# A change to a kernel

A Trainium2 kernel in raw Bass. Each change is traced through the code before it is run; then its result is given, and at the end why.

## The inputs

The reference program's inputs, by name, type and shape:

~~~text
x: float32 [8, 64, 256]
ctx_1024: float32 [8, 256, 256]
mask_Bx1xSxS2_ff1: float32 [8, 1, 64, 256]
L0_xattn_qkv_w: float32 [768, 256]
L0_xattn_qkv_b: float32 [768]
L0_xattn_sa_out_w: float32 [256, 256]
L0_xattn_sa_out_b: float32 [256]
L0_xattn_in_proj_w: float32 [768, 256]
L0_xattn_in_proj_b: float32 [768]
L0_xattn_mha_out_w: float32 [256, 256]
L0_xattn_mha_out_b: float32 [256]
L0_xattn_lin1_w: float32 [1024, 256]
L0_xattn_lin1_b: float32 [1024]
L0_xattn_lin2_w: float32 [256, 1024]
L0_xattn_lin2_b: float32 [256]
L0_xattn_ln1_g: float32 [256]
L0_xattn_ln1_b: float32 [256]
L0_xattn_ln2_g: float32 [256]
L0_xattn_ln2_b: float32 [256]
L0_xattn_ln3_g: float32 [256]
L0_xattn_ln3_b: float32 [256]
L0_attn_Wq: float32 [256, 256]
L0_attn_Wk: float32 [256, 256]
L0_attn_Wv: float32 [256, 512]
L0_attn_Wg: float32 [256, 512]
L0_attn_Wo: float32 [512, 256]
L0_attn_gn_weight: float32 [128]
L0_ffn_W1: float32 [256, 1024]
L0_ffn_b1: float32 [1024]
L0_ffn_W2: float32 [1024, 256]
L0_ffn_b2: float32 [256]
L0_ffn_ln_gamma: float32 [256]
L0_ffn_ln_beta: float32 [256]
L0_ffn_Wr: float32 [256, 8]
L0_ffn_br: float32 [8]
L1_xattn_Wq: float32 [16, 256, 16]
L1_xattn_bq: float32 [16, 16]
L1_xattn_Wk: float32 [16, 256, 16]
L1_xattn_bk: float32 [16, 16]
L1_xattn_Wv: float32 [16, 256, 16]
L1_xattn_bv: float32 [16, 16]
L1_xattn_Wo: float32 [256, 256]
L1_xattn_bo: float32 [256]
L1_attn_Wq: float32 [1024, 256]
L1_attn_Wk: float32 [1024, 256]
L1_attn_Wv: float32 [1024, 256]
L1_attn_Wo: float32 [256, 1024]
L1_attn_rel_emb: float32 [32, 16]
L1_ffn_gate_w: float32 [12, 256]
L1_ffn_expert_bias: float32 [12]
L1_ffn_w1: float32 [8, 512, 256]
L1_ffn_w2: float32 [8, 256, 512]
~~~

## The kernel

This version passes the check below. Parts that the changes do not touch are left out, as marked.

~~~python
from contextlib import ExitStack
import numpy as np
import concourse.bass as bass
from concourse import mybir
F32 = mybir.dt.float32
F32R = mybir.dt.float32r
BF16 = mybir.dt.bfloat16
U16 = mybir.dt.uint16
I32 = mybir.dt.int32
U32 = mybir.dt.uint32
ALU = mybir.AluOpType
ACT = mybir.ActivationFunctionType
AX = mybir.AxisListType
P = 128
NB, SQ, SK, D = 8, 64, 256, 256
T = NB * SQ
NT = T // P
NH = 2
# ... lines 19 to 29 left out
COL_AT = {n: sum(COL_N[m] for m in COLS[:i]) for i, n in enumerate(COLS)}
# ... lines 31 to 34 left out
ROW_AT = {n: sum(ROW_N[m] for m in ROWS[:i]) for i, n in enumerate(ROWS)}
# ... lines 36 to 38 left out
def job_order():
# ... lines 40 to 42 left out
    def search(n=1):
        for _ in range(n):
            s, summing = divmod(parts[0], 2)
            parts[0] += 1
            out.append(("tot" if summing else "cnt", s))
    def attention(p, n_s, steps):
        if p == "d":
            out.extend([("dK", 0), ("dV", 0)])
        for i in range(NB + 1):
            for s in range(n_s):
                if i < NB:
                    out.append((p + "S", i, s))
                if i > 0:
                    out.append((p + "PT", i - 1, s))
                if i < NB and s < 2:
                    search(steps)
            if i + 1 < NB:
                out.extend([(p + "K", i + 1), (p + "V", i + 1)])
            if i < NB and long_batch(i):
                search(steps)
            if i > 0:
                out.append((p + "O", i - 1))
            if i < NB and long_batch(i):
                search(steps)
    for n in ("aT0", "av", "aso", "aT1", "aq"):
        out.extend([(n, h) for h in H])
        if n == "aso":
            out.extend([("aK", 0), ("aV", 0)])
# ... lines 71 to 74 left out
    for n in ("amo", "aT2"):
        out.extend([(n, h) for h in H])
        search()
    for h in H:
        out.extend([("af1", 0, h, f) for f in range(4)])
        if h == 0:
            search()
    for h in H:
        out.extend([("af2", 0, h)])
        search()
# ... lines 85 to 96 stand in the diff
        if t > 0:
            out.extend([("bO", t - 1, 0), ("bO", t - 1, 1)])
        if t < NT:
            search()
    out.extend([("bOT", t) for t in range(NT)])
    search()
    out.extend([("bwo", h) for h in H])
    search()
    out.extend([("cT", h) for h in H])
    search()
    for h in H:
        for f in range(4):
            out.append(("c1", 0, h, f))
            search()
        if h == 0:
            for n in ("cT2", "cr"):
                out.extend([(n, g) for g in H])
                search()
    out.extend([("c2", 0, h) for h in H])
    out.extend([("c1", 1, h, f) for h in H for f in range(4)])
    out.extend([("c2", 1, h) for h in H])
    out.extend([("dT", h) for h in H])
    out.extend([("dq", h) for h in H])
    attention("d", 4, 0)
    out.extend([("dmo", h) for h in H])
    def project(n, h, chunks):
        out.extend([(n, h, c) for c in chunks])
    def per_tile(n, t):
        out.extend([(n, t, i) for i in range(2)])
    def scores(t):
        out.extend([("eS", t, bp, hp) for bp in range(2) for hp in range(2)])
    out.append(("eT", 0))
    project("eq", 0, range(4))
    out.append(("eT", 1))
# ... lines 131 to 146 left out
    out.append(("ewo", 0))
# ... lines 148 to 150 left out
    out.append(("ewo", 1))
    per_tile("eO", 3)
    out.extend([("fT", 0), ("fg", 0)])
    out.extend([("f1", 0, f) for f in range(4)])
    out.extend([("fT", 1), ("fg", 1)])
    for e in range(NE + 1):
        if 0 < e < NE:
            out.extend([("f1", e, f) for f in range(4)])
        if e > 0:
            out.extend([("f2", e - 1, h) for h in H])
# ... lines 161 to 165 left out
def _build(nc, A, out, ctx):
# ... lines 167 to 169 left out
    def S(name):
        if name not in sems:
            sems[name] = ctx.enter_context(nc.semaphore(name))
        return sems[name]
# ... lines 174 to 187 left out
    with ExitStack() as earlier:
        FV, FK, BIG, RB, RC, CTX, KQV = region(earlier, "", F32)
    FVr, FKr, BIGr, RBr, RCr, CTXr, KQVr = region(ctx, "_r", F32R)
    X = sb("X", [P, NT, D])
    Z = sb("Z", [P, NT, D])
    Y = sb("Y", [P, NT, D])
    FT = sb("FT", [P, 2, T])
    RA = sb("RA", [P, 7168])
    PR = sb("PR", [P, 4, 512])
    PT = sb("PT", [P, 4, 512])
# ... lines 198 to 201 left out
    rot = sb("rot", [P, 2, SQ])
    decay = sb("decay", [P, 4, SQ])
# ... lines 204 to 209 left out
    st = sb("st", [P, NT, 6])
    mv = sb("mv", [P, NT, 2])
    lnv = sb("lnv", [P, NT])
    rstd = sb("rstd", [P, NT])
# ... lines 214 to 217 left out
    ms = sb("ms", [P, NT, 4])
# ... lines 219 to 243 left out
    def part(region, at, *shape):
        n = int(np.prod(shape))
        v = region[:, at:at + n]
        if len(shape) == 2:
            v = v.rearrange("p (a b) -> p a b", a=shape[0])
        if len(shape) == 3:
            v = v.rearrange("p (a b c) -> p a b c", a=shape[0], b=shape[1])
        return v
    KT = KQV[:, 0:1024].rearrange("p (b c n) -> p b c n", b=2, c=2)
    VB = KQV[:, 1024:2048].rearrange("p (b c n) -> p b c n", b=2, c=2)
    QD = KQV[:, 2048:4096].rearrange("p (b c h n) -> p b c h n", b=2, c=2, h=8)
# ... lines 255 to 261 stand in the diff
    c_w2 = [part(RC, 2048, 8, 256), part(RC, 6144, 8, 256)]
    d_wq, d_wk, d_wv, d_wo = (part(RA, 512 * i, 2, 256) for i in range(4))
    d_mask = part(RB, 0, NB, SK)
    e_raw = [RC[:, 2048 * i:2048 * i + 2048] for i in range(4)]
    ctx_r = CTXr[:].rearrange("p k n -> p (k n)")
    e_high = [BIGr[:, 6144:8192], RBr[:, 2624:4672], ctx_r[:, 0:2048], RBr[:, 0:2048]]
    e_low = [RCr[:, 2048 * i:2048 * i + 2048] for i in range(4)]
    e_wq, e_wk, e_wv = ([w.rearrange("p (k n) -> p k n", k=2) for w in (e_high[i], e_low[i])] for i in range(3))
    e_wo = [w.rearrange("p (k n) -> p k n", k=8) for w in (e_high[3], e_low[3])]
    x_split = [FVr[:], FKr[:]]
    e_out = [part(BIGr, 0, 8, HT), part(BIGr, 2048, 8, HT)]
    e_bias = part(RB, 2048, 8, SQ)
    e_causal = part(RB, 2560, SQ)
# ... lines 275 to 279 left out
    f_act = [part(RC, 4096 + 2048 * i, 4, T) for i in range(2)]
    a_hid = part(BIG, 0, 8, T)
    b_v, b_g = part(BIG, 0, NT, 512), part(BIG, 2048, NT, 512)
    b_sq = part(KQV, 2048, NT, 512)
    b_o, b_ot = part(RA, 2048, NT, 512), part(RA, 4608, 4, T)
    c_hid = [part(BIG, 0, 8, T), part(BIG, 4096, 8, T)]
    e_q = [part(BIG, 0, 8, HT), part(CTX[:].rearrange("p k n -> p (k n)"), 2048, 8, HT)]
    e_k = [part(BIG, 2048, 8, HT), part(RA, 0, 8, HT)]
    e_v = part(BIG, 4096, 2, 1024)
    f_hid = [[part(BIGr, 4096 * i + 2048 * j, 4, T) for j in range(2)] for i in range(2)]
    inv_diag = {"a": FK[:].rearrange("p k n -> p (k n)").rearrange("p (a j n) -> p a j n", a=2, j=4),
# ... lines 291 to 294 left out
    w_size = [PT[:].rearrange("p a n -> p (a n)"), PR[:].rearrange("p a n -> p (a n)")]
# ... lines 296 to 302 left out
    def over(ap, n):
        return ap.unsqueeze(1).to_broadcast([ap.shape[0], n, ap.shape[1]])
# ... lines 305 to 314 left out
    def taken(name):
        return free[JOBS[name][0]]
    def finished(eng, name):
        b, u = JOBS[name]
        eng.wait_ge(full[b], u + 1)
        return psum[:, b, :]
# ... lines 321 to 324 left out
    tiles = [slice(2 * h, 2 * h + 2) for h in range(NH)]
    @block.sync
    def _(sp):
        def load(dst, name, src=None):
            sp.dma_start(dst, A[name] if src is None else src).then_inc(S("ld_" + name), 16)
        for t in range(NT):
            sp.dma_start(X[:, t, :], A["x"][t * P:(t + 1) * P, :]).then_inc(S(f"ld_x{t // 2}"), 16)
        load(ident[:], "ident")
        load(cols[:], "cols")
        load(a_wv, "v_w")
        load(rows[:], "rows", A["rows"].to_broadcast([P, NROW]))
        load(a_so, "so_w")
        load(a_wk, "k_w")
        load(a_wcv, "cv_w")
        load(CTX[:, :, 0:SK], "ctx0", A["ctx"][:, :, 0:SK])
        load(c_w1[0], "ffn_w1")
        load(c_w2[0], "ffn_w2")
        load(kwant[:], "kwant")
        load(a_wq, "q_w")
        load(CTX[:, :, SK:], "ctx", A["ctx"][:, :, SK:])
        load(hmask[:], "hmask")
        load(a_mo, "mo_w")
# ... lines 347 to 355 stand in the diff
        load(rot[:], "rot")
        load(decay[:], "decay")
        load(Wr[:], "Wr")
        load(gw[:], "gw")
        load(iota12[:], "iota12")
        finished(sp, ("af2", 0, 1))
        load(d_wq, "xq_w")
# ... lines 363 to 368 stand in the diff
        load(e_bias, "rbias")
        load(e_causal, "causal")
        finished(sp, ("c2", 1, 1))
        for i, name in enumerate(("eq_w", "ek_w", "ev_w", "eo_w")):
            load(e_raw[i], name, A[name].rearrange("p k n -> p (k n)"))
        for e in range(NE):
            if e >= 2:
                sp.wait_ge(S("f_w_low"), e - 1)
            sp.dma_start(f_raw[e % 2], A["fw"][e]).then_inc(S(f"ld_f{e % 2}"), 16)
        for h in range(NH):
            written(sp, ("f2", NE - 1, h))
            for t in (2 * h, 2 * h + 1):
                sp.dma_start(out[t * P:(t + 1) * P, :], X[:, t, :]).then_inc(S("stored"), 16)
        sp.wait_ge(S("stored"), 16 * NT)
    @block.tensor
    def _(pe):
        parts = [0]
        def loaded(*names):
            for n in names:
                pe.wait_ge(S("ld_" + n), 16)
# ... lines 389 to 411 left out
        def split_matmul(dst, lhs, rhs, first=True, last=True):
            for n, (a, b) in enumerate(PASSES):
                ins = pe.matmul(dst, lhs(a), rhs(b), start=(first and n == 0), stop=(last and n == 2))
            return ins
        def search():
            s, summing = divmod(parts[0], 2)
            parts[0] += 1
            if not summing:
                ps = claim(pe, ("cnt", s))
                for q in range(1, 4):
                    pe.wait_ge(S("smask_ready"), 3 * s + q)
                    for i in range(16):
                        ins = pe.matmul(ps[:, q:q + 1], smask[:, q, i * P:(i + 1) * P], onesb[:],
                                        start=(i == 0), stop=(i == 15))
                ins.then_inc(filled(("cnt", s)), 1)
            else:
                ps = claim(pe, ("tot", s))
                written(pe, ("cnt", s))
                pe.matmul(ps[:, 0:8], onesf[:], cnt[:], start=True, stop=True).then_inc(filled(("tot", s)), 1)
# ... lines 431 to 439 left out
        def attention(p, wk, wv, n_s, steps):
# ... lines 441 to 455 left out
            def p_transpose(b, s):
# ... lines 457 to 463 left out
                ins.then_inc(filled((p + "PT", b, s)), 1)
            if p == "d":
                keys_values(p, wk, wv, 0)
            for i in range(NB + 1):
# ... lines 468 to 487 left out
                if i > 0:
                    for s in range(n_s):
                        written(pe, (p + "PT", i - 1, s))
# ... lines 491 to 500 left out
        loaded("ident", "v_w")
        pe.wait_ge(S("ones_ready"), 2)
        for h in range(NH):
            pe.wait_ge(S("a_z0"), h + 1)
            to_fm("aT0", h, Z)
# ... lines 506 to 508 left out
        loaded("so_w")
        for h in range(NH):
            written(pe, ("av", h))
            tm(("aso", h), FV, h, a_so, 2)
        loaded("k_w", "cv_w", "ctx0")
        keys_values("a", a_wk, a_wcv, 0)
        for h in range(NH):
            pe.wait_ge(S("a_z1"), h + 1)
            to_fm("aT1", h, Z)
        search()
        loaded("q_w")
# ... lines 520 to 523 left out
        loaded("ctx")
        attention("a", a_wk, a_wcv, 2, 1)
        search()
        loaded("mo_w")
# ... lines 528 to 531 left out
        for h in range(NH):
            pe.wait_ge(S("a_z2"), h + 1)
            to_fm("aT2", h, Z)
        search()
        loaded("lin1_w", "lin2_w")
        for h in range(NH):
            written(pe, ("aT2", h))
            for f in range(4):
                ffn_in(("af1", 0, h, f), a_l1, h)
            if h == 0:
                search()
        for h in range(NH):
            ffn_out("af1", "af2", 0, h, 4, a_hid, a_l2)
            search()
        for h in range(NH):
# ... lines 547 to 556 stand in the diff
        for t in range(NT):
            for n, w in (("bv", b_wv), ("bg", b_wg)):
                ps = claim(pe, (n, t))
# ... lines 560 to 566 stand in the diff
                    pe.wait_ge(S("b_qk"), 2 * (t // 2 + 1))
                for hp in range(2):
                    claim(pe, ("bS", t, hp))
                for bp, c in ((0, 0), (0, 1), (1, 0), (1, 1)):
                    tok = slice(t * P + bp * 64, t * P + bp * 64 + 64)
                    for hp in range(2):
                        ps = bank(("bS", t, hp)).rearrange("p (c n) -> p c n", n=SQ)
                        ins = pe.matmul(ps[bp * 64:bp * 64 + 64, c, :], FK[hp * 64:hp * 64 + 64, c, tok],
                                        FV[hp * 64:hp * 64 + 64, c, tok], start=True, stop=True)
                        if (bp, c) == (1, 1):
                            ins.then_inc(filled(("bS", t, hp)), 1)
            if t > 0:
                for hp in range(2):
                    written(pe, ("bS", t - 1, hp))
                written(pe, ("bv", t - 1))
                for bp in range(2):
                    claim(pe, ("bO", t - 1, bp))
                for hd in range(4):
                    for bp in range(2):
                        at = slice(bp * 64, bp * 64 + 64)
                        ps = bank(("bO", t - 1, bp))
                        ins = pe.matmul(ps[at, hd * P:(hd + 1) * P], PR[at, t - 1, hd * SQ:(hd + 1) * SQ],
# ... lines 589 to 591 left out
            if t < NT:
                search()
        for t in range(NT):
# ... lines 595 to 600 left out
        loaded("ro_w")
# ... lines 602 to 606 left out
        for h in range(NH):
            pe.wait_ge(S("c_z"), h + 1)
            to_fm("cT", h, Z)
        search()
        loaded("Wr", "ffn_w1", "ffn_w2")
        for h in range(NH):
# ... lines 613 to 616 left out
            if h == 0:
                for g in range(NH):
                    pe.wait_ge(S("c_y"), g + 1)
                    to_fm("cT2", g, Y)
                search()
                for g in range(NH):
                    written(pe, ("cT2", g))
                    tm(("cr", g), FV, g, Wr, 2, 8)
# ... lines 625 to 690 left out
        def turned(t):
# ... lines 692 to 793 left out
    def _(act):
# ... lines 795 to 807 left out
        def copy_fm(name, dst, bias=None, scale=1.0, func=ACT.Identity):
            ps = finished(act, name).rearrange("p (c n) -> p c n", c=2)
            if bias is None:
                act.activation(dst, ps, ACT.Copy, scale=scale).then_inc(taken(name), 1)
# ... lines 812 to 814 left out
            ins.then_inc(taken(name), 1)
        def search():
            s = steps_done[0]
            steps_done[0] += 1
            act.wait_ge(S("cand_ready"), s + 1)
            act.activation(smask[:, 0, :], KEY[:, 0, :], ACT.Sign, bias=nbias[:], accum_out=signs[:])\
               .then_inc(S("signs_ready"), 1)
# ... lines 822 to 832 left out
        def attention(p, n_s, kb):
            if p == "d":
                keys_values(p, kb, n_s, 0)
            for b in range(NB):
                for s in range(n_s):
# ... lines 838 to 855 left out
                    ins.then_inc(taken(("aS", b, s)) if p == "a" else S("d_p"), 1)
# ... lines 857 to 868 left out
        for h in range(NH):
            copy_fm(("av", h), FV[:, :, half[h]], bias2("v_b"))
# ... lines 871 to 883 left out
        for h in range(NH):
            for f in range(4):
                copy_fm(("af1", 0, h, f), a_hid[:, 2 * f:2 * f + 2, half[h]], bias2("lin1_b", 2 * f), func=ACT.Relu)
        search()
        norm(0)
        norm(0)
        norm(1)
# ... lines 891 to 904 stand in the diff
        def root(t):
            act.wait_ge(S("b_ms"), t + 1)
            link(act.activation(ms[:, t, :], ms[:, t, :], ACT.Ln, bias=eps[:], scale=1.0 / 128))
            act.activation(ms[:, t, :], ms[:, t, :], ACT.Exp, scale=-0.5).then_inc(S("b_rms"), 1)
        for t in range(NT):
            for bp in range(2):
                at = slice(bp * 64, bp * 64 + 64)
                ps = finished(act, ("bO", t, bp))
                act.activation(b_sq[at, t, :], ps[at, :], ACT.Square)
                act.activation(b_o[at, t, :], ps[at, :], ACT.Copy).then_inc(taken(("bO", t, bp)), 1)
            if t > 0:
                root(t - 1)
        root(NT - 1)
        for t in range(NT):
            ps = finished(act, ("bOT", t)).rearrange("p (c n) -> p c n", c=4)
            act.activation(b_ot[:, :, t * P:(t + 1) * P], ps, ACT.Copy).then_inc(taken(("bOT", t)), 1)
# ... lines 921 to 932 left out
        for h in range(NH):
# ... lines 934 to 937 left out
            if h == 0:
                for g in range(NH):
                    copy_fm(("cT2", g), FV[:, :, half[g]])
# ... lines 941 to 954 left out
        def high_stream(h):
            ps = finished(act, ("eT", h)).rearrange("p (c n) -> p c n", c=2)
            act.activation(x_split[0][:, :, half[h]], ps, ACT.Copy).then_inc(S("e_x_high"), 1)
# ... lines 958 to 963 left out
        def e_values(t):
            for n in range(2):
                ps = finished(act, ("ev", t, n))
                act.activation(e_v[:, t % 2, n * 512:(n + 1) * 512], ps, ACT.Copy).then_inc(taken(("ev", t, n)), 1)
# ... lines 968 to 971 left out
        def outputs(t):
            if t >= 2:
                finished(act, ("ewo", 0))
            for bp in range(2):
                ps = finished(act, ("eO", t, bp)).rearrange("p (c n) -> p c n", c=8)
                at = (t % 2) * P + bp * SQ
                act.activation(e_out[0][:, :, at:at + SQ], ps, ACT.Copy).then_inc(S("e_out_high"), 1)
        def gate_input(h):
            ps = finished(act, ("fT", h)).rearrange("p (c n) -> p c n", c=2)
            act.activation(FT[:, :, half[h]], ps, ACT.Copy)
            act.activation(x_split[0][:, :, half[h]], ps, ACT.Copy).then_inc(taken(("fT", h)), 1)
# ... lines 983 to 1009 left out
        for e in range(NE):
            for f in range(4):
# ... lines 1012 to 1015 left out
                act.activation(f_act[e % 2][:, f, :], ps, ACT.Silu).then_inc(taken(("f1", e, f)), 1)
# ... lines 1017 to 1020 left out
    def _(dve):
# ... lines 1022 to 1037 left out
        def normalise(h, src, dst, n, signal, gain=None, shift=None):
# ... lines 1039 to 1058 left out
        def add_norm(name, h, signal, gain, shift):
# ... lines 1060 to 1062 left out
            dve.tensor_tensor(y, ps, y, ALU.add).then_inc(taken(job), 1)
# ... lines 1064 to 1096 left out
        def next_bit(s):
# ... lines 1098 to 1101 left out
            else:
                ins.then_inc(taken(("tot", s)), 1)
# ... lines 1104 to 1108 left out
            else:
                dve.scalar_tensor_tensor(out=nbias[:], in0=fewer[:, 0:1], scalar=-bit(s), in1=nnext[:],
                                         op0=ALU.mult, op1=ALU.add).then_inc(S("cand_ready"), 1)
        def last_high(s):
            tot = bank(("tot", s))[:, 0:8]
            dve.tensor_tensor(totals[:], tot, fewer[:], ALU.mult).then_inc(taken(("tot", s)), 1)
            written(dve, ("tot", s))
            link(dve.tensor_tensor(base[:], base[:], totals[:], ALU.max))
        def accept(s):
            if s < NSTEP1:
                tot = bank(("tot", s))[:, 0:8]
                dve.tensor_tensor(totals[:], tot, fewer[:], ALU.mult).then_inc(taken(("tot", s)), 1)
# ... lines 1121 to 1158 left out
        def search():
            s, summing = divmod(parts[0], 2)
            parts[0] += 1
            if not summing:
                dve.wait_ge(S("signs_ready"), s + 1)
                dve.tensor_scalar(cnt[:, 0:1], signs[:], -0.5, LIN * D / P / 2, ALU.mult, ALU.add)
                ps = finished(dve, ("cnt", s))
                dve.tensor_copy(cnt[:, 1:4], ps[:, 1:4]).then_inc(taken(("cnt", s)), 1)
                return
            finished(dve, ("tot", s))
            next_bit(s)
            if s == NSTEP1 - 1:
                last_high(s)
            if s + 1 < N_SEARCH:
                compare(s + 1)
# ... lines 1174 to 1182 left out
        def perturb(src, size, dst, spare, q, signal=None):
# ... lines 1184 to 1193 left out
        def perturb_first():
            for f in range(4):
                src, size, dst, spare = (w.rearrange("p (k n) -> p k n", k=2)[:, :, f * D:(f + 1) * D]
                                         for w in (w1f, w_size[0], RC[:, 4096:6144], scratch))
                perturb(src, size, dst, spare, 0, "w1_perturbed")
        def perturb_second():
            for f in range(4):
                src, size, dst, spare = (w[:, 512 * f:512 * f + 512]
                                         for w in (w2f, w_size[1], RC[:, 6144:8192], scratch))
                perturb(src, size, dst, spare, 1, "w2_perturbed")
        def attention(p, n_s, even, vb):
            def transposed(b, s):
# ... lines 1206 to 1209 left out
                dve.tensor_copy(PT[:, n % 4, :], ps).then_inc(taken((p + "PT", b, s)), 1)
# ... lines 1211 to 1219 left out
            for i in range(NB + 1):
                for s in range(n_s):
                    if i < NB:
# ... lines 1223 to 1229 left out
                        else:
# ... lines 1231 to 1237 left out
                            ins.then_inc(taken(("dS", i, s)), 1)
                            written(dve, ("dS", i, s))
                            dve.tensor_scalar(nmx[:, i % 2, 2 * s:2 * s + 2], rmx[:, i % 2, 2 * s:2 * s + 2], -1.0,
                                              None, ALU.mult).then_inc(S("d_max"), 1)
# ... lines 1242 to 1251 left out
                if i > 0:
                    b = i - 1
                    ps = finished(dve, (p + "O", b)).rearrange("p (c g n) -> p c g n", c=4, g=2)
                    tok = slice(b * SQ, (b + 1) * SQ)
                    for c in range(2):
                        ins = dve.tensor_scalar(FT[:, c, tok], ps[:, c, 0, :], hmask[:, even:even + 1], col(vb, c),
                                                ALU.mult, ALU.add)
                    link(ins)
                    ins = dve.scalar_tensor_tensor(out=FT[:, :, tok], in0=ps[:, 0:2, 1, :],
                                                   scalar=hmask[:, even + 1:even + 2], in1=FT[:, :, tok],
                                                   op0=ALU.mult, op1=ALU.add)
                    ins.then_inc(taken((p + "O", b)), 1)
# ... lines 1264 to 1272 left out
        def low_stream(h):
            dve.wait_ge(S("e_x_high"), h + 1)
            ps = finished(dve, ("eT", h)).rearrange("p (c n) -> p c n", c=2)
            dve.tensor_tensor(x_split[1][:, :, half[h]], ps, x_split[0][:, :, half[h]], ALU.subtract)\
               .then_inc(taken(("eT", h)), 1)
# ... lines 1278 to 1283 left out
        for h in range(NH):
            normalise(h, X, Z, h + 1, "a_z0")
# ... lines 1286 to 1292 left out
        for h in range(NH):
            ps = finished(dve, ("aq", h)).rearrange("p (c n) -> p c n", c=2)
            for c in range(2):
                ins = dve.tensor_scalar(FV[:, c, half[h]], ps[:, c, :], col("q_b", c), 32.0 ** -0.5, ALU.add, ALU.mult)
            ins.then_inc(taken(("aq", h)), 1)
# ... lines 1298 to 1306 left out
        for _ in range(3):
            search()
        for h in range(NH):
            add_norm(("af2", 0), h, None, "ln3_g", "ln3_b")
            ins = dve.tensor_tensor(X[:, tiles[h], :], X[:, tiles[h], :], Z[:, tiles[h], :], ALU.add)
            link(ins)
            norm_half(h, "b_z")
        search()
        dve.wait_ge(S("b_z"), 2)
        search()
# ... lines 1317 to 1334 stand in the diff
                ps = finished(dve, ("bS", t, hp)).rearrange("p (c n) -> p c n", n=SQ)
                dst = PR[:, t, 0:256].rearrange("p (c g n) -> p c g n", c=2, g=2)[:, :, hp, :]
                dec = decay[:].rearrange("p (c g) n -> p c g n", g=2)[:, :, hp, :]
                dve.tensor_tensor(dst, ps[:, 0:2, :], dec, ALU.mult).then_inc(taken(("bS", t, hp)), 1)
            search()
        def squares(t):
            for bp in range(2):
                written(dve, ("bO", t, bp))
            dve.tensor_reduce(ms[:, t, :], b_sq[:, t, :].rearrange("p (a n) -> p a n", a=4), AX.X, ALU.add)\
               .then_inc(S("b_ms"), 1)
        squares(0)
        for t in range(NT):
            if t + 1 < NT:
# ... lines 1348 to 1350 left out
            link(dve.tensor_tensor(o4, o4, each(ms[:, t, :], 128), ALU.mult))
            dve.wait_ge(S("b_gain"), t + 1)
            dve.tensor_tensor(b_o[:, t, :], b_o[:, t, :], b_g[:, t, :], ALU.mult).then_inc(S("b_gated"), 1)
        search()
        for h in range(NH):
            ps = finished(dve, ("bwo", h)).rearrange("p (c n) -> p c n", c=2)
            dve.tensor_tensor(X[:, tiles[h], :], X[:, tiles[h], :], ps, ALU.add).then_inc(taken(("bwo", h)), 1)
# ... lines 1358 to 1361 left out
        plain_norm("c_y", Z, Y, "f_g", "f_b")
        for _ in range(6):
            search()
        for h in range(NH):
            ps = finished(dve, ("cr", h)).rearrange("p (c n) -> p c n", c=2)
            dve.tensor_tensor(lgt[:, tiles[h], 0:8], ps[:, :, 0:8], over(row("br"), 2), ALU.add)\
               .then_inc(taken(("cr", h)), 1)
# ... lines 1369 to 1374 left out
        for _ in range(5):
# ... lines 1376 to 1381 left out
        dve.tensor_reduce(sm[:, 20:24], lg, AX.X, ALU.add)
        link(dve.tensor_reduce(sm[:, 24:28], lgt[:, :, 1:8], AX.X, ALU.add))
        link(dve.reciprocal(sm[:, 20:24], sm[:, 20:24]))
        w_clean, w_others = sm[:, 32:36], sm[:, 36:40]
        dve.tensor_tensor(w_clean, lgt[:, :, 0], sm[:, 20:24], ALU.mult)
        link(dve.tensor_tensor(w_others, sm[:, 24:28], sm[:, 20:24], ALU.mult))
        def add_bias2(weight, b2):
            for t in range(NT):
                ins = dve.scalar_tensor_tensor(out=X[:, t, :], in0=b2, scalar=weight[:, t:t + 1], in1=X[:, t, :],
                                               op0=ALU.mult, op1=ALU.add)
            link(ins)
        def add_expert(e, weight):
            for h in range(NH):
                ps = finished(dve, ("c2", e, h)).rearrange("p (c n) -> p c n", c=2)
                for t in (2 * h, 2 * h + 1):
                    ins = dve.scalar_tensor_tensor(out=X[:, t, :], in0=ps[:, t % 2, :],
                                                   scalar=weight[:, t:t + 1],
                                                   in1=X[:, t, :], op0=ALU.mult, op1=ALU.add)
                ins.then_inc(taken(("c2", e, h)), 1)
# ... lines 1401 to 1415 left out
        for h in range(NH):
# ... lines 1417 to 1419 left out
            ins.then_inc(taken(("dq", h)), 1)
        attention("d", 4, 14, "xv_b")
        for h in range(NH):
            ps = finished(dve, ("dmo", h)).rearrange("p (c n) -> p c n", c=2)
            xs = X[:, tiles[h], :]
            dve.tensor_tensor(xs, xs, ps, ALU.add).then_inc(taken(("dmo", h)), 1)
# ... lines 1426 to 1432 left out
        def biased(t):
# ... lines 1434 to 1436 left out
            for bp in range(2):
                for hp in range(2):
                    at = slice(hp * 64, hp * 64 + 64)
                    ps = finished(dve, ("eS", t, bp, hp)).rearrange("p (c n) -> p c n", n=SQ)
                    dst = p2.rearrange("p (c g n) -> p c g n", c=8, g=2)[at, :, bp, :]
                    dve.tensor_tensor(dst, ps[at], e_bias[at], ALU.add).then_inc(taken(("eS", t, bp, hp)), 1)
# ... lines 1443 to 1446 left out
        def shift(t):
            pv, mx = per_head(t)
            link(dve.tensor_reduce(mx, pv, AX.X, ALU.max))
            dve.tensor_tensor(pv, pv, each(mx, SQ), ALU.subtract).then_inc(S("e_shifted"), 1)
        def normalised(t):
# ... lines 1452 to 1455 left out
            dve.tensor_tensor(pv, pv, each(mx, SQ), ALU.mult).then_inc(S("e_p"), 1)
        def transposed(t):
            for s in range(2):
# ... lines 1459 to 1461 left out
                dve.tensor_copy(PT[:, 2 * (t % 2) + s, :], ps).then_inc(taken(("ePT", t, s)), 1)
        def low_outputs(t):
            if t >= 2:
                finished(dve, ("ewo", 0))
            for bp in range(2):
# ... lines 1467 to 1469 left out
                dve.tensor_tensor(e_out[1][:, :, at], ps, e_out[0][:, :, at], ALU.subtract)\
                   .then_inc(taken(("eO", t, bp)), 1)
        def add_outputs(h):
            ps = finished(dve, ("ewo", h)).rearrange("p (c n) -> p c n", c=2)
            dve.tensor_tensor(X[:, tiles[h], :], X[:, tiles[h], :], ps, ALU.add).then_inc(taken(("ewo", h)), 1)
# ... lines 1475 to 1516 left out
        for h in range(NH):
            ps = finished(dve, ("fg", h)).rearrange("p (c n) -> p c n", c=2)
            dve.tensor_tensor(lgt[:, tiles[h], :], ps[:, :, 0:12], over(row("eb"), 2), ALU.add)\
               .then_inc(taken(("fg", h)), 1)
# ... lines 1521 to 1529 left out
        link(dve.tensor_tensor(sm[:, 12:16], sm[:, 0:4], sm[:, 8:12], ALU.mult))
        for t in range(NT):
            dve.tensor_scalar(wgt[:, t, :], iota12[:], i8f[:, t, 0:1], sm[:, 8 + t:9 + t], ALU.is_equal, ALU.mult)
            link(dve.tensor_scalar(lgt[:, t, :], iota12[:], i8f[:, t, 1:2], sm[:, 12 + t:13 + t], ALU.is_equal,
                                   ALU.mult))
        link(dve.tensor_tensor(wgt[:], wgt[:], lgt[:], ALU.add))
        link(dve.tensor_reduce(sm[:, 16:20], wgt[:, :, 8:12], AX.X, ALU.add))
        for t in range(NT):
            ins = dve.scalar_tensor_tensor(out=X[:, t, :], in0=Z[:, t, :], scalar=sm[:, 16 + t:17 + t],
                                           in1=X[:, t, :], op0=ALU.mult, op1=ALU.add)
        link(ins)
        for e in range(NE + 1):
# ... lines 1542 to 1548 left out
            if e > 0:
                for h in range(NH):
                    name = ("f2", e - 1, h)
                    ps = finished(dve, name).rearrange("p (c n) -> p c n", c=2)
                    for t in (2 * h, 2 * h + 1):
                        ins = dve.scalar_tensor_tensor(out=X[:, t, :], in0=ps[:, t % 2, :],
                                                       scalar=wgt[:, t, e - 1:e],
                                                       in1=X[:, t, :], op0=ALU.mult, op1=ALU.add)
                    ins.then_inc(taken(name), 1)
# ... lines 1558 to 1561 left out
    def _(pool):
        def attention(p, n_h, n_s, m0):
            def block_diagonal(b):
# ... lines 1565 to 1568 left out
                tok = slice(b * SQ, (b + 1) * SQ)
                for c in range(2):
                    ins = pool.tensor_tensor(QD[:, b % 2, c, 0:n_h, :], over(FV[:, c, tok], n_h),
                                             each(hmask[:, m0:m0 + n_h], SQ), ALU.mult)
                ins.then_inc(S(p + "_qd_ready"), 1)
            def divisors(b):
                for s in range(n_s):
                    if b >= 2:
                        finished(pool, (p + "PT", b - 2, s))
                    pool.wait_ge(S(p + "_rinv"), n_s * b + s + 1)
                    for j in (2 * s, 2 * s + 1):
                        ins = pool.tensor_scalar(inv_diag[p][:, b % 2, j, :], ident[:], rinv[:, b % 2, j:j + 1], None,
                                                 ALU.mult)
# ... lines 1582 to 1589 left out
        def low_part(i):
            pool.wait_ge(S("e_w_high"), i + 1)
            pool.tensor_tensor(e_low[i], e_raw[i], e_high[i], ALU.subtract).then_inc(S("e_w_low"), 1)
        for q, name in ((0, "ffn_w1"), (1, "ffn_w2")):
            pool.wait_ge(S("ld_" + name), 16)
            src = RC[:, 2048 * q:2048 * q + 2048].bitcast(U16)[:, 0::2]
            pool.tensor_copy(low_half[:, q, :], src).then_inc(S("low_halves"), 1)
        pool.wait_ge(S("ld_hmask"), 16)
# ... lines 1598 to 1607 stand in the diff
            written(pool, ("bg", t))
            g4 = b_g[:, t, :].rearrange("p (a n) -> p a n", a=4)
            pool.tensor_tensor(g4, g4, over(row("gn"), 4), ALU.mult).then_inc(S("b_gain"), 1)
        attention("d", 8, 4, 4)
        pool.wait_ge(S("f_x_low"), 2)
        for e in range(1, NE):
            pool.wait_ge(S("f_w_high"), e + 1)
            pool.tensor_tensor(f_split[e % 3][1], f_raw[e % 2], f_split[e % 3][0], ALU.subtract)\
                .then_inc(S("f_w_low"), 1)
def _bucket(rel, num_buckets=32, max_distance=128):
    nb = num_buckets // 2
    buckets = (rel > 0).astype(np.int32) * nb
    rel_abs = np.abs(rel)
    max_exact = nb // 2
    large = max_exact + (np.log(np.maximum(rel_abs, 1).astype(np.float32) / np.float32(max_exact))
                         / np.float32(np.log(max_distance / max_exact)) * (nb - max_exact)).astype(np.int32)
    return buckets + np.where(rel_abs < max_exact, rel_abs, np.minimum(large, nb - 1))
def kernel(**inputs):
    import concourse.bacc as _bacc
    from concourse.bass_utils import run_bass_kernel_spmd as _run
    I = {k: np.asarray(v) for k, v in inputs.items()}
    f32 = np.float32
    def kmajor(w):
        k, n = w.shape
        return np.ascontiguousarray(w.reshape(k // P, P, n).transpose(1, 0, 2))
    a = {}
    a["x"] = np.ascontiguousarray(I["x"].reshape(T, D))
    a["ctx"] = kmajor(I["ctx_1024"].reshape(NB * SK, D).T)
    a["mask"] = np.ascontiguousarray(I["mask_Bx1xSxS2_ff1"][:, 0].transpose(1, 0, 2))
    qkv, inp = I["L0_xattn_qkv_w"], I["L0_xattn_in_proj_w"]
    a["v_w"] = kmajor(qkv[512:].T)
    a["so_w"] = kmajor(I["L0_xattn_sa_out_w"].T)
    a["q_w"], a["k_w"], a["cv_w"] = (kmajor(inp[256 * i:256 * i + 256].T) for i in range(3))
# ... lines 1641 to 1649 stand in the diff
    for n in "qkv":
        a[f"x{n}_w"] = kmajor(I["L1_xattn_W" + n].transpose(1, 0, 2).reshape(D, D))
        a[f"e{n}_w"] = kmajor(I["L1_attn_W" + n].T)
    a["xo_w"] = kmajor(I["L1_xattn_Wo"])
    a["eo_w"] = kmajor(I["L1_attn_Wo"].T)
    a["gw"] = kmajor(I["L1_ffn_gate_w"].T)
    fw1 = I["L1_ffn_w1"].transpose(0, 2, 1).reshape(NE, 2, P, DFF).transpose(0, 2, 1, 3)
    fw2 = I["L1_ffn_w2"].transpose(0, 2, 1).reshape(NE, 4, P, D).transpose(0, 2, 1, 3)
    a["fw"] = np.concatenate([fw1.reshape(NE, P, -1), fw2.reshape(NE, P, -1)], axis=2)
    colv = {"v_b": I["L0_xattn_qkv_b"][512:], "q_b": I["L0_xattn_in_proj_b"][:256],
            "k_b": I["L0_xattn_in_proj_b"][256:512], "cv_b": I["L0_xattn_in_proj_b"][512:],
            "lin1_b": I["L0_xattn_lin1_b"], "ffn_b1": I["L0_ffn_b1"], "ffn_b2": I["L0_ffn_b2"],
            "xq_b": I["L1_xattn_bq"].reshape(-1), "xk_b": I["L1_xattn_bk"].reshape(-1),
            "xv_b": I["L1_xattn_bv"].reshape(-1)}
    a["cols"] = np.ascontiguousarray(np.concatenate([colv[n].reshape(-1, P).T for n in COLS], axis=1))
    rowv = {"so_b": I["L0_xattn_sa_out_b"], "ln1_g": I["L0_xattn_ln1_g"], "ln1_b": I["L0_xattn_ln1_b"],
            "mo_b": I["L0_xattn_mha_out_b"], "ln2_g": I["L0_xattn_ln2_g"], "ln2_b": I["L0_xattn_ln2_b"],
            "lin2_b": I["L0_xattn_lin2_b"], "ln3_g": I["L0_xattn_ln3_g"], "ln3_b": I["L0_xattn_ln3_b"],
            "gn": I["L0_attn_gn_weight"], "f_g": I["L0_ffn_ln_gamma"], "f_b": I["L0_ffn_ln_beta"],
            "ffn_b2": I["L0_ffn_b2"], "xo_b": I["L1_xattn_bo"], "br": I["L0_ffn_br"],
            "eb": I["L1_ffn_expert_bias"]}
    a["rows"] = np.ascontiguousarray(np.concatenate([rowv[n] for n in ROWS])[None, :])
    p = np.arange(P)
    a["ident"] = np.eye(P, dtype=f32)
    a["hmask"] = np.concatenate([p[:, None] // 32 == np.arange(4), p[:, None] // 16 == np.arange(8),
                                 p[:, None] // 32 % 2 == np.arange(2), p[:, None] // 16 % 2 == np.arange(2)],
                                1).astype(f32)
    inv_freq = f32(1.0) / np.power(f32(10000.0), np.arange(0, 64, 2, dtype=f32) / f32(64))
    ang = (np.arange(SQ, dtype=f32)[None, :] * inv_freq[p % 32][:, None]).astype(f32)
    sign = np.where(p % 64 < 32, -1.0, 1.0).astype(f32)[:, None]
    a["rot"] = np.ascontiguousarray(np.stack([np.cos(ang), np.sin(ang) * sign], 1).astype(f32))
    gamma = 1.0 - np.exp2(-5.0 - np.arange(4))
    j, i = (p % 64)[:, None, None], np.arange(SQ)[None, None, :]
    a["decay"] = np.where(i >= j, gamma[None, :, None] ** np.maximum(i - j, 0) / 8.0, 0.0).astype(f32)
    a["iota12"] = np.tile(np.arange(12, dtype=f32), (P, 1))
    ranks = []
    for size in (LIN * D, LIN * D, LIN, D):
        k = max(1, int(size * 0.1 / 2))
        ranks.append((size - k + 1, k))
    want = [ranks[0][0], ranks[1][0], ranks[0][1], ranks[1][1], ranks[2][0], ranks[3][0], ranks[2][1], ranks[3][1]]
    a["kwant"] = np.tile(np.array(want, f32), (P, 1))
    rel = np.arange(SQ)[:, None] - np.arange(SQ)[None, :]
    e = I["L1_attn_rel_emb"][_bucket(rel)]
    a["rbias"] = np.ascontiguousarray(e.reshape(SQ, SQ, 8, 2).transpose(3, 0, 2, 1).reshape(P, 8, SQ))
    a["causal"] = np.where(rel[p % 64] < 0, CAUSAL_NEG, 0.0).astype(f32)
# ... lines 1695 to 1700 left out
    return r.results[0]["out_x"].reshape(NB, SQ, D)
~~~

## The check

Each version is built for the chip and then run in the instruction-level simulator with its race detector on. The run must end, and the outputs must be finite and agree with the reference within bounds. A version can fail by a data race, a semaphore race, a deadlock, NaN or inf, wrong values, a read of memory that it has not written, or a refusal by the build. The simulator fills memory that was never written with NaN and refuses most reads of bytes that still belong to an earlier tile. The race detector takes semaphore waits and drains, with what follows from them, as order. Queue order serves between TensorE's matmuls and transposes, except in the row-tile case below; on another engine it does not order a compute instruction's write after an earlier compute instruction's read, whatever the distance. It also counts as data races, when nothing orders them, two engines on one PSUM bank and 32-partition quadrant, reads included; two matmuls from different row tiles of one tiling mode into one bank and quadrant; and two Pool instructions in which different Q7 cores both read or both write the same 16 partitions, the cores being counted from each operand's start partition. A wait on an engine's compute instruction covers its earlier compute instructions. Most reads of SBUF or PSUM bytes last written under another tensor's name are refused, padding included.

## Change 1, to the kernel above

~~~diff
--- before.py
+++ after.py
@@ -85,12 +85,13 @@
     out.extend([("bT", h) for h in H])
     search()
     for h in H:
-        for a in ("bq", "bqs", "bk", "bks"):
+        for a in ("bq", "bk"):
             out.append((a, h))
             search()
     for t in range(NT):
-        out.extend([("bv", t), ("bg", t)])
-        search()
+        for a in ("bv", "bg"):
+            out.append((a, t))
+            search()
     for t in range(NT + 1):
         if t < NT:
             out.extend([("bS", t, 0), ("bS", t, 1)])
@@ -255,7 +256,8 @@
     a_wv, a_so, a_wq, a_wk, a_wcv, a_mo = (part(RA, 512 * i, 2, 256) for i in range(6))
     a_l1 = part(RA, 3072, 2, 1024)
     a_l2 = part(RA, 5120, 8, 256)
-    b_wq, b_wqs, b_wk, b_wks = (part(RB, 512 * i, 2, 256) for i in range(4))
+    b_wq, b_wk = (part(RB, 512 * i, 2, 256) for i in range(2))
+    b_raw, b_turned = [Y, Z], PT[:].rearrange("p (h a) n -> p h a n", h=2)
     b_wv, b_wg = part(RB, 2048, 2, 512), part(RB, 3072, 2, 512)
     b_wo = part(RB, 4096, 4, 256)
     c_w1 = [part(RC, 0, 2, 1024), part(RC, 4096, 2, 1024)]
@@ -347,9 +349,7 @@
         load(a_l1, "lin1_w")
         load(a_l2, "lin2_w")
         load(b_wq, "rq_w")
-        load(b_wqs, "rqs_w")
         load(b_wk, "rk_w")
-        load(b_wks, "rks_w")
         load(b_wv, "rv_w")
         load(b_wg, "rg_w")
         load(b_wo, "ro_w")
@@ -363,6 +363,12 @@
         load(d_wk, "xk_w")
         load(d_wv, "xv_w")
         load(d_wo, "xo_w")
+        for h in range(NH):
+            for i in range(2):
+                sp.wait_ge(S("b_raw"), 2 * h + i + 1)
+                for p in range(0, P, 32):
+                    sp.dma_start(b_turned[p:p + 32, h, i, :].rearrange("p (t n) -> p t n", t=2),
+                                 b_raw[i][p ^ 32:(p ^ 32) + 32, tiles[h], :]).then_inc(S(f"b_swapped_{'qk'[i]}{h}"), 16)
         finished(sp, ("bwo", 1))
         for hp in range(2):
             sp.dma_start(d_mask[hp * 64:hp * 64 + 64], A["mask"]).then_inc(S("ld_mask"), 16)
@@ -547,10 +553,10 @@
             pe.wait_ge(S("b_z"), h + 1)
             to_fm("bT", h, Z)
         search()
-        loaded("rq_w", "rqs_w", "rk_w", "rks_w")
+        loaded("rq_w", "rk_w")
         for h in range(NH):
             written(pe, ("bT", h))
-            for n, w in (("bq", b_wq), ("bqs", b_wqs), ("bk", b_wk), ("bks", b_wks)):
+            for n, w in (("bq", b_wq), ("bk", b_wk)):
                 fm((n, h), w, 0, FT, half[h])
                 search()
         loaded("rv_w", "rg_w")
@@ -560,7 +566,7 @@
                 for k in range(2):
                     ins = pe.matmul(ps, FT[:, k, t * P:(t + 1) * P], w[:, k, :], start=(k == 0), stop=(k == 1))
                 ins.then_inc(filled((n, t)), 1)
-            search()
+                search()
         for t in range(NT + 1):
             if t < NT:
                 if t % 2 == 0:
@@ -891,14 +897,20 @@
         norm(1)
         for h in range(NH):
             copy_fm(("bT", h), FT[:, :, half[h]])
-        for _ in range(5):
+        def raw(n, h):
+            ps = finished(act, (n, h)).rearrange("p (t n) -> p t n", t=2)
+            act.activation(b_raw[n == "bk"][:, tiles[h], :], ps, ACT.Copy).then_inc(S("b_raw"), 1)
+        search()
+        for h in range(NH):
+            raw("bq", h)
             search()
+            raw("bk", h)
         for t in range(NT):
             act.activation(b_v[:, t, :], finished(act, ("bv", t)), ACT.Copy).then_inc(taken(("bv", t)), 1)
+            search()
             act.activation(b_g[:, t, :], finished(act, ("bg", t)), ACT.Silu).then_inc(taken(("bg", t)), 1)
-            if t % 2 == 1:
-                search()
         act.preload_act_table_set(TABLE)
+        act.wait_ge(S("b_qk"), 4)
         act.activation(w_size[0], w1f, ACT.Abs).then_inc(S("w_sizes"), 1)
         search()
         search()
@@ -1317,18 +1329,15 @@
         for n in ("rot", "decay"):
             dve.wait_ge(S("ld_" + n), 16)
         for h in range(NH):
-            for a, b, dst, turned in (("bq", "bqs", FV, Y), ("bk", "bks", FK, Z)):
+            for a, dst in (("bq", FV), ("bk", FK)):
+                dve.wait_ge(S("b_raw"), 2 * h + (a == "bk") + 1)
                 ps = finished(dve, (a, h)).rearrange("p (c m s) -> p c m s", c=2, s=SQ)
                 for c in range(2):
                     ins = dve.tensor_tensor(dst[:, c, half[h]].rearrange("p (m s) -> p m s", s=SQ), ps[:, c],
                                             over(rot[:, 0, :], 4), ALU.mult)
                 ins.then_inc(taken((a, h)), 1)
                 search()
-                ps = finished(dve, (b, h)).rearrange("p (m s) -> p m s", s=SQ)
-                y = turned[:, tiles[h], :].rearrange("p t (m s) -> p (t m) s", s=SQ)
-                dve.tensor_tensor(y, ps, over(rot[:, 1, :], 8), ALU.mult).then_inc(taken((b, h)), 1)
-                search()
-        for t in range(NT):
+        for _ in range(2 * NT):
             search()
         for t in range(NT):
             for hp in range(2):
@@ -1598,10 +1607,16 @@
         pool.wait_ge(S("ld_ident"), 16)
         attention("a", 4, 2, 0)
         for h in range(NH):
-            for b, dst, turned in (("bqs", FV, Y), ("bks", FK, Z)):
+            for i, (b, dst) in enumerate((("bq", FV), ("bk", FK))):
+                n = 2 * h + i + 1
+                pool.wait_ge(S("ld_rot"), 16)
+                pool.wait_ge(S(f"b_swapped_{'qk'[i]}{h}"), 64)
+                y = b_turned[:, h, i, :].rearrange("p (m s) -> p m s", s=SQ)
+                pool.tensor_tensor(y, y, over(rot[:, 1, :], 8), ALU.mult).then_inc(S("b_rotated"), 1)
+                pool.wait_ge(S("b_rotated"), n)
                 written(pool, (b, h))
                 d = dst[:, :, half[h]]
-                pool.tensor_tensor(d, d, turned[:, tiles[h], :], ALU.add)\
+                pool.tensor_tensor(d, d, b_turned[:, h, i, :].rearrange("p (t n) -> p t n", t=2), ALU.add)\
                     .then_inc(S("b_qk"), 1)
         pool.wait_ge(S("ld_rows"), 16)
         for t in range(NT):
@@ -1641,9 +1656,7 @@
     a["mo_w"] = kmajor(I["L0_xattn_mha_out_w"].T)
     a["lin1_w"] = kmajor(I["L0_xattn_lin1_w"].T)
     a["lin2_w"] = kmajor(I["L0_xattn_lin2_w"].T)
-    swap = (np.arange(256) // 64) * 64 + (np.arange(256) % 64 + 32) % 64
     a["rq_w"], a["rk_w"] = kmajor(I["L0_attn_Wq"]), kmajor(I["L0_attn_Wk"])
-    a["rqs_w"], a["rks_w"] = kmajor(I["L0_attn_Wq"][:, swap]), kmajor(I["L0_attn_Wk"][:, swap])
     a["rv_w"], a["rg_w"], a["ro_w"] = (kmajor(I["L0_attn_W" + n]) for n in "vgo")
     a["ffn_w1"], a["ffn_w2"] = kmajor(I["L0_ffn_W1"]), kmajor(I["L0_ffn_W2"])
     a["Wr"] = kmajor(I["L0_ffn_Wr"])
~~~

### Trace

1. Hunks, in the diff's order.
 - job_order: drops jobs bqs and bks; a search now follows each of bq, bk, bv and bg.
 - Views: b_wq and b_wk only, in RB 0..1023; b_raw = [Y, Z]; b_turned = PT as [128, 2, 2, 512].
 - SP: two loads go; 16 partition-swapping DMAs Y/Z → PT are added, with semaphores b_raw and b_swapped_{q,k}{0,1}.
 - PE: two projections instead of four; search moved inside the bv/bg loop.
 - ACT: raw copies from PSUM to Y/Z; searches re-spaced; a wait on b_qk ≥ 4 before w_size[0].
 - DVE: waits on b_raw, loses the sine product, runs 2·NT searches.
 - Pool: waits, multiplies PT by the sines in place, then adds.
 - Host: the swapped weights go.

2. Search totals. job_order before: 8 + 4 = 12; after: 2·2 + 4·2 = 12. PE: 4 + 8 = 12. DVE before: 8 + 4; after: 4 + `range(2 * NT)` = 12. ACT before: 5 + 2 = 7; after: 1 + 2 + 4 = 7. All agree. Job order and PE order also match: bT, search, bq0, search, bk0, search, bq1, search, bk1, search, bv0, search, bg0, search, and so on.

3. Is the bT search a "cnt" or a "tot"? It decides whether ACT's new interleaving can block. From bT on, job_order prints 1 + 12 + 4 (bS loop) + 1 + 1 + 1 + 8 + 2 = 30 searches. Steps come in cnt/tot pairs and the last must be a tot, so the bT search is a cnt. Call it 24, as parity is all that matters: cnts in the zone are 24, 26, ..., 36, seven, as many as ACT's searches.

4. Could ACT be a step ahead or behind? After the zone the bS loop has searches 37–40, with cnts 38 and 40, and ACT prints two searches before its bO copies. Ahead, the second would serve 42, whose candidate comes from tot 41, after bOT; that in turn needs ACT's later bO copies, so the passing kernel would hang. Behind, DVE would block at 40 before `squares(0)`, while ACT reaches `root` and waits on b_ms. The alignment is therefore fixed: ACT's first search here serves 24.

5. Run the zone. ACT: search 24, raw bq0 (b_raw 1), search 26, raw bk0 (2), raw bq1 (3), search 28, raw bk1 (4).
 DVE: search 24; b_raw ≥ 1, bq0 product; tot 25, giving the candidate for 26; b_raw ≥ 2; bk0; 26; b_raw ≥ 3; bq1; tot 27, giving the candidate for 28; b_raw ≥ 4; bk1; 28.
 Search 26 on ACT needs DVE's 25, which needs only raw bq0, already issued. Search 28 needs 27, which needs raw bq1, also earlier. No circle.
 In the t loop, ACT's search after bv0 serves 30; its candidate comes from 29, which PE issues right after bv0. At the last trip 36 follows tot 35, after bv3. The same order holds.

6. Bank claims. JOBS' assignment is left out. Wherever a claim waits on an earlier job, that job's release depends only on the earlier steps of the chain just run; the release of bk0, for example, needs raw bk0 and DVE's product.

7. Bank bq/bk now has two readers, ACT and DVE. The Trainium skill's PSUM page says two engines' reads of one bank and quadrant collide. DVE's `dve.wait_ge(S("b_raw"), 2 * h + (a == "bk") + 1)` precedes its read, and b_raw is attached to ACT's reading instruction. Values 1, 2, 3, 4 match bq0, bk0, bq1, bk1. DVE's `taken` then releases the bank only after both reads.

8. ACT now writes Y and Z. Is PE still transposing Z, or DVE still using either? ACT's two `copy_fm(("bT", h), ...)` calls wait for both transposes, and PE's transposes waited b_z 1 and 2 from DVE. So PE's reads of Z and DVE's earlier work on Y and Z are all covered. The half being written, `tiles[h]`, is disjoint from the half SP reads for the other h.

9. SP's position: the loop follows the weight loads and `finished(sp, ("af2", 0, 1))`, and stands before `finished(sp, ("bwo", 1))`. af2 precedes bq on PE, and bwo needs b_qk only downstream. Had the DMAs stood after bwo they would have hung; they do not.

10. DMA contents. p = 0, 32, 64, 96 take source rows 32, 0, 96, 64. Destination [32, 2, 256] against source [32, 2, 256]. The removed host index (f % 64 + 32) % 64 within each 64 is p ^ 32 inside a 128-row chunk, so the rows are right. Y's tile axis holds chunk c of 256 tokens, matching `(t n)`. Each (i, h) has its own semaphore with four DMAs of 16, and Pool waits 64: all four are needed, so mixed partial completions, which the DMA page of the Trainium skill warns of, cannot satisfy it early.

11. PT as destination. Its earlier writer, DVE's transposes in attention a, precedes b_z; its earlier reader, PE's aO, precedes bq on PE. SP's wait on b_raw follows ACT's wait on bq, which covers both. After it, `w_size[0]` is the same PT, written by ACT's Abs. Can that overtake Pool's reads? `act.wait_ge(S("b_qk"), 4)` stands in front, and the fourth b_qk is on Pool's last add. Does that wait hang? b_qk needs b_swapped and DVE's product of bk1, both upstream of it; DVE's bk1 needs raw bk1, already issued.

12. Pool: y is [128, 8, 64], the sines broadcast to [128, 8, 64]; all operands are SBUF. The product is in place, each core on its own partitions; `wait_ge(S("b_rotated"), n)` with n = 1, 2, 3, 4 orders the add after it. `written(pool, (b, h))` orders DVE's FV/FK write before the add; the body of `written` is left out, but it serves this purpose for the old names. ld_rot is awaited. PE's `b_qk` waits of 2 and 4 match.

13. Later uses of Y and Z: `norm_half(h, "c_z")` writes Z and plain_norm writes Y, both after bS has passed b_qk ≥ 4, which implies b_swapped, so SP's reads are over. RB 1024..2047 has no reader left until d_mask is loaded. The net gain is four semaphores, and no storage is added.

14. Weighing. No step leaves an unordered pair or a circle. The riskiest new access is the reuse of PT for the swapped rows ahead of the Abs sizes; it is closed by `act.wait_ge(S("b_qk"), 4)`. The interleaving of ACT's raw copies and searches would block under the other parity, but step 3 excludes that. The residual doubt lies in the omitted bank table. The forecast is a pass.

Verdict before the run: it passes the check (chance of passing: 88 in 100).

### Result

The version passed the check. It also gave the right result on a Trainium2 chip.

## Why change 1 passed

A near version failed with a semaphore race:

~~~text
SemaphoreRace: Pool (I-7894) waits for semaphore $150 b_swapped >= 64, which can be met by SP (I-89) (incremented it to 16), SP (I-90) (incremented it to 32), SP (I-91) (incremented it to 48), SP (I-92) (incremented it to 64) and also by SP (I-90) (incremented it to 32), SP (I-91) (incremented it to 48), SP (I-92) (incremented it to 64), SP (I-94) (incremented it to 80): on hardware the wait may pass after either.
~~~

From that version to this one:

~~~diff
--- before.py
+++ after.py
@@ -369,5 +369,5 @@
                 for p in range(0, P, 32):
                     sp.dma_start(b_turned[p:p + 32, h, i, :].rearrange("p (t n) -> p t n", t=2),
-                                 b_raw[i][p ^ 32:(p ^ 32) + 32, tiles[h], :]).then_inc(S("b_swapped"), 16)
+                                 b_raw[i][p ^ 32:(p ^ 32) + 32, tiles[h], :]).then_inc(S(f"b_swapped_{'qk'[i]}{h}"), 16)
         finished(sp, ("bwo", 1))
         for hp in range(2):
@@ -1611,5 +1611,5 @@
                 n = 2 * h + i + 1
                 pool.wait_ge(S("ld_rot"), 16)
-                pool.wait_ge(S("b_swapped"), 64 * n)
+                pool.wait_ge(S(f"b_swapped_{'qk'[i]}{h}"), 64)
                 y = b_turned[:, h, i, :].rearrange("p (m s) -> p m s", s=SQ)
                 pool.tensor_tensor(y, y, over(rot[:, 1, :], 8), ALU.mult).then_inc(S("b_rotated"), 1)
~~~

The easiest place to break is the completion of the partition-swapping DMAs. SP issues four per group, and `sp.wait_ge(S("b_raw"), 2 * h + i + 1)` waits only for ACT's copy. It does not wait for the previous group's DMAs, so two groups can be in flight together.

The near version counted all sixteen on one `b_swapped` and had Pool wait for `64 * n`. Its message says the wait for 64 can be met by I-89 to I-92, or by I-90, I-91, I-92 and I-94. I-94 takes the count to 80, so it is the fifth DMA, the next group's first. The first piece could then be missing while Pool multiplies that slice of `b_turned`.

The version here uses `S(f"b_swapped_{'qk'[i]}{h}")` and waits for 64. Each semaphore receives exactly four increments of 16, so only all four DMAs can meet the wait. The deciding rule is in the message, and the DMA page of the Trainium skill agrees: two DMAs in flight must not share a semaphore whose wait could be filled by the later one.

Reuse of PT is closed separately: `act.wait_ge(S("b_qk"), 4)` puts Pool's four adds, and so its reads of `b_turned`, before ACT writes `w_size[0]`. No run of a version without that wait is shown.

The trace in hindsight. The forecast was right. Step 10 decided it: it counted four DMAs of 16 per semaphore against a wait for 64, the very point on which the near version failed. Step 11 closed the other main risk with `act.wait_ge(S("b_qk"), 4)`.



Step 3 infers the search parity from the premise that the last step is a "tot". Its seven cnts agree with ACT's seven searches; step 4 takes that parity as given and fixes ACT's alignment from the passing kernel. Step 6 rests on the left-out bank table, and step 12 on the left-out body of `written`. The pass settles both doubts for the simulator; the separate chip run gave the right result.

To carry over. When a change issues several groups of DMAs that can be in flight together, check that each wait's count can be reached only by the DMAs it guards. A semaphore per group, waited to its full total, does that.
